# A change to a kernel

A Trainium2 kernel in Tile for eight cores. Each change is traced through the code before it is run; then its result is given, and at the end why.

## The inputs

From the reference program:

~~~python
kernel_name = 'mk_decoder_postln_d1_seqx_r4_56c701'
~~~

The reference program's inputs, by name, type and shape, before any split over the cores:

~~~text
x: bfloat16 [1, 2048, 256]
ctx_1024: bfloat16 [1, 1601, 256]
L0_attn_Wq: bfloat16 [64, 256]
L0_attn_Wk: bfloat16 [64, 256]
L0_attn_Wv: bfloat16 [64, 256]
L0_attn_Wo: bfloat16 [256, 64]
L0_xattn_Wq: bfloat16 [256, 1024]
L0_xattn_Wkv: bfloat16 [256, 2048]
L0_xattn_Wout: bfloat16 [1024, 256]
L0_xattn_bout: bfloat16 [256]
L0_ffn_w1_w: bfloat16 [1024, 256]
L0_ffn_w1_s: bfloat16 [1024]
L0_ffn_w2_w: bfloat16 [1024, 256]
L0_ffn_w2_s: bfloat16 [1024]
L0_ffn_h1_w: bfloat16 [1024, 1024]
L0_ffn_h1_s: bfloat16 [1024]
L0_ffn_h2_w: bfloat16 [1024, 1024]
L0_ffn_h2_s: bfloat16 [1024]
L0_ffn_w3_w: bfloat16 [256, 1024]
L0_ffn_w3_s: bfloat16 [256]
~~~

## The kernel

This version passes the check below.

~~~python
import numpy as np
import concourse.bass as bass
import concourse.tile as tile
from concourse import mybir
from concourse.expressions import smin
from concourse.libnrt import ArmIdentity, get_dma_mask_from_physical
BF = mybir.dt.bfloat16
F32 = mybir.dt.float32
AF = mybir.ActivationFunctionType
OP = mybir.AluOpType
ET = mybir.EngineType
AX = ("core_a", "core_b", "hbm")
NCTX = 1601
D = 256
H = 1024
ROWS = 256
CORES = 128
def _bf16(v):
    b = (int(np.float32(v).view(np.uint32)) + 0x8000) & 0xFFFF0000
    return float(np.uint32(b).view(np.float32))
EDEN = (_bf16(1e-6), _bf16(1e-6 - _bf16(1e-6)))
def input_shard_spec():
    return {"x": (None, AX, None), "L0_xattn_Wkv": (AX, None)}
def _table():
    t = np.zeros((8, 16), np.float32)
    for r in range(8):
        t[r, 0:8] = np.arange(8) < r
        t[r, 8] = -float(256 * r - min(256 * r, NCTX - 256))
        t[r, 9] = float(NCTX - 256 * r)
    return t
def kernel(tc, ins, outs):
    nc = tc.nc
    out = outs[0]
    x, ctx = ins["x"], ins["ctx_1024"]
    wq, wk, wv, wo = (ins["L0_attn_W" + c] for c in "qkvo")
    xwkv, xwout, xbout = ins["L0_xattn_Wkv"], ins["L0_xattn_Wout"], ins["L0_xattn_bout"]
    w1, w2, h1, h2, w3 = (ins["L0_ffn_%s_w" % n] for n in ("w1", "w2", "h1", "h2", "w3"))
    s1, s2, sh1, sh2, s3 = (ins["L0_ffn_%s_s" % n] for n in ("w1", "w2", "h1", "h2", "w3"))
    dep_sync = mybir.DependencyInfo(mybir.DependencyClass.Sync, mybir.DependencyReason.DATA)
    table = nc.inline_tensor(_table(), name="rank_table")
    with (
        tc.sbuf_pool(name="sb", bufs=1) as sb,
        tc.psum_pool(name="ps", bufs=1) as pp,
        tc.manual_schedule(engines={ET.PE, ET.Activation, ET.DVE, ET.Pool, ET.SP}),
    ):
        def bank(i, name, dt=F32):
            return pp.tile([128, 512 if dt == F32 else 1024], dt, name=name, tag="b%d" % i, bufs=1)
        def T(shape, dt, name, **kw):
            return sb.tile(shape, dt, name=name, **kw)
        def transpose(dst, src, n=128):
            nc.tensor.transpose(dst, src, ident[:, 0:n])
        dif = T([128, 2, ROWS], F32, "dif")
        nc.gpsimd.iota(dif[:], pattern=[[-128, 2], [1, ROWS]], base=0, channel_multiplier=-1,
                       allow_small_or_imprecise_dtypes=True)
        xo = T([128, 2, D], BF, "xo")
        nc.sync.dma_start(out=xo[:], in_=x[0].rearrange("(j p) d -> p j d", p=128))
        wn = T([128, 3, D], BF, "wn")
        for i, w in enumerate((wk, wv, wq)):
            nc.sync.dma_start(out=wn[0:64, i, :], in_=w[:, :])
        xwv = T([32, H], BF, "xwv")
        nc.gpsimd.dma_start(out=xwv[:], in_=xwkv[:, H : 2 * H])
        xwo = T([128, 8, D], BF, "xwo")
        def load_xwo(eng, a, b):
            eng.dma_start(out=xwo[:, a:b, :], in_=xwout[a * 128 : b * 128, :].rearrange("(b p) d -> p b d", p=128))
        load_xwo(nc.gpsimd, 0, 2)
        load_xwo(nc.gpsimd, 2, 4)
        load_xwo(nc.sync, 4, 8)
        won = T([128, 2, 128], BF, "won")
        nc.sync.dma_start(out=won[:, :, 0:64], in_=wo[:, :].rearrange("(j p) k -> p j k", p=128))
        win = [T([128, 8, D], BF, "win%d" % i) for i in range(2)]
        def load_win(i, a, b):
            return nc.sync.dma_start(out=win[i][:, a:b, :], in_=(w1, w2)[i][a * 128 : b * 128, :].rearrange(
                "(b p) d -> p b d", p=128))
        load_win(0, 0, 2)
        load_win(1, 0, 2)
        zt = T([128, 512], BF, "zt")
        nc.vector.memset(zt[:], 0.0)
        eps = T([128, 1], F32, "eps")
        nc.vector.memset(eps[:], 1e-5)
        junk = T([128, 1], F32, "junk")
        nc.scalar.activation(junk[:], eps[:], AF.Exp)
        pid = nc.scalar.partition_id()
        tab = T([128, 16], F32, "tab")
        nc.scalar.dma_start(out=tab[:], in_=table[bass.ds(pid, 1), :].to_broadcast([128, 16]))
        ctxa = T([128, 2, D], BF, "ctxa")
        nc.vector.memset(wn[64:128], 0.0)
        ident = T([128, 128], BF, "ident")
        nc.vector.tensor_scalar(ident[:], dif[:, 0, 0:128], 0.0, None, op0=OP.is_equal)
        kf = T([128, 2, 128], BF, "kf")
        nc.vector.memset(kf[:, :, 64:128], 0.0)
        vo = T([128, 2, 65], BF, "vo")
        nc.vector.memset(vo[:, :, 64:65], 1.0)
        c128 = T([128, 128], BF, "c128")
        nc.vector.memset(c128[:], 1.0 / 128)
        ones = T([128, 128], BF, "ones")
        nc.vector.memset(ones[:], 1.0)
        nc.vector.memset(won[:, :, 64:128], 0.0)
        xwvT = T([128, 384], BF, "xwvT")
        nc.vector.memset(xwvT[:, 256:384], 0.0)
        qT = T([128, ROWS], BF, "qT")
        nc.vector.memset(qT[64:128, :], 0.0)
        imask = T([128, 8, 128], BF, "imask")
        nc.vector.memset(imask[:], 0.0)
        ex = T([128, 8, 66], BF, "ex")
        nc.vector.memset(ex[64:128, :, :], 0.0)
        bo = T([128, D], BF, "bo")
        nc.vector.memset(bo[:], 0.0)
        scn = T([128, 128], BF, "scn")
        nc.vector.memset(scn[:], 0.0)
        woT = T([65, D + 1], BF, "woT")
        eden = T([128, D + 1], BF, "eden")
        tri = T([128, 128], BF, "tri")
        mhalf = T([128, 1], F32, "mhalf")
        nc.gpsimd.memset(mhalf[:], -0.5)
        nc.sync.dma_start(out=bo[0:1, :], in_=xbout[None, :])
        exc = T([128, 8, 2], BF, "exc")
        M = T([128, 2, D], BF, "M")
        every = [T([128, 8, D], BF, "every%d" % j) for j in range(2)]
        pw = bank(7, "pw")
        def warm(n, cols=128):
            for _ in range(n):
                nc.tensor.matmul(pw[:, 0:cols], zt[:, 0:128], zt[:, 0:cols], start=True, stop=True)
        with tc.collective(
            replica_groups=[list(range(8))], shared_outs=[ex[:], exc[:], M[:]], sems=3
        ) as cc:
            warm(4, 512)
            warm(1)
            xoT = T([128, 2, ROWS], BF, "xoT")
            wT = T([128, 3, 2, 64], BF, "wT")
            px_ = [bank(k, "px_%d" % k, BF) for k in range(2)]
            pwT = [bank(2 + i, "pwT%d" % i, BF) for i in range(3)]
            def wtrans(i):
                for k in range(2):
                    transpose(pwT[i][:, k * 64 : k * 64 + 64], wn[:, i, k * 128 : k * 128 + 128], 64)
                nc.scalar.copy(wT[:, i].rearrange("p k c -> p (k c)"), pwT[i][:, 0:128])
            for k in range(2):
                for j in range(2):
                    transpose(px_[k][:, j * 128 : j * 128 + 128], xo[:, j, k * 128 : k * 128 + 128])
                nc.vector.tensor_copy(xoT[:, k, :], px_[k][:, 0:256])
            wtrans(0)
            nc.scalar.dma_start(out=ctxa[:], in_=ctx[0, bass.ds(smin(pid * 256, NCTX - 256), 256), :].rearrange(
                "(j p) d -> p j d", p=128))
            warm(2, 176)
            wtrans(1)
            pk, pv = bank(5, "pk"), bank(6, "pv")
            for j in range(2):
                o = pk[:, j * 64 : j * 64 + 64]
                nc.tensor.matmul(o, c128[:], ones[:, 0:64], start=True, stop=False)
                for k in range(2):
                    nc.tensor.matmul(o, xoT[:, k, j * 128 : j * 128 + 128], wT[:, 0, k, :],
                                     start=False, stop=(k == 1))
            warm(1, 160)
            ke = T([128, 128], F32, "ke")
            nc.scalar.activation(ke[:], pk[:, 0:128], AF.Exp, bias=-1.0)
            for j in range(2):
                for k in range(2):
                    nc.tensor.matmul(pv[:, j * 64 : j * 64 + 64], xoT[:, k, j * 128 : j * 128 + 128],
                                     wT[:, 1, k, :], start=(k == 0), stop=(k == 1))
            nc.vector.memset(eden[:], 0.0)
            nc.vector.memset(eden[0:2, D : D + 1], EDEN[1])
            nc.vector.memset(eden[0:1, D : D + 1], EDEN[0])
            nc.vector.memset(woT[:], 0.0)
            nc.vector.memset(woT[64:65, D : D + 1], 1.0)
            nc.scalar.copy(vo[:, :, 0:64], pv[:, 0:128].rearrange("p (j c) -> p j c", j=2))
            nc.vector.scalar_tensor_tensor(kf[:, :, 0:64], ke[:].rearrange("p (j c) -> p j c", j=2), 1.0,
                                           pk[:, 0:128].rearrange("p (j c) -> p j c", j=2),
                                           op0=OP.min, op1=OP.max)
            wtrans(2)
            pxw = bank(3, "pxw", BF)
            for ib in range(8):
                nc.tensor.transpose(pxw[:, ib * 32 : ib * 32 + 32], xwv[:, ib * 128 : ib * 128 + 128],
                                    ident[0:32, 0:32])
            nc.scalar.copy(xwvT[:, 0:256], pxw[:, 0:256])
            pS = bank(2, "pS")
            for j in range(2):
                nc.tensor.matmul(pS[:, 0:65], kf[:, j, :], vo[:, j, :], start=(j == 0), stop=(j == 1))
            rm = T([128, 2], BF, "rm")
            nc.vector.tensor_scalar(rm[:], dif[:, :, 0], tab[:, 8:9], None, op0=OP.is_le)
            pay = T([64, 66], BF, "pay")
            nc.gpsimd.memset(pay[:], 0.0)
            paid = nc.vector.tensor_copy(pay[:, 0:65], pS[0:64, 0:65])
            nc.vector.tensor_scalar(tri[:], dif[:, 0, 0:128], 0.0, None, op0=OP.is_ge)
            sel = T([128, 2, ROWS], BF, "sel")
            nc.vector.tensor_scalar(sel[:], dif[:], tab[:, 8:9], None, op0=OP.is_equal)
            nc.gpsimd.tensor_tensor(imask[:, :, 0:64], ident[:, 0:64].unsqueeze(1).to_broadcast([128, 8, 64]),
                                    tab[:, 0:8].unsqueeze(2).to_broadcast([128, 8, 64]), op=OP.mult)
            cc.remote_dma_broadcast_einops(ex[0:64], pay[:], remote_sem=cc.sems[0], repeat="R p f -> S p R f")
            cc.wait_inc(cc.sems[0], 16, acquire=[ex[:]])
            def behind(load, inst):
                tc.add_manual_dep(load.ins, inst.ins.name, dep_sync, reason="the send goes first")
            pM = bank(3, "pM")
            def m_rows(bs):
                for ib in bs:
                    nc.tensor.matmul(pM[:, 0:256], xwvT[:, ib * 32 : ib * 32 + 128], xwo[:, ib, :],
                                     start=(ib == 0), stop=(ib == 7))
            pq = [bank(j, "pq%d" % j) for j in range(2)]
            qe = [T([64, 128], F32, "qe%d" % j) for j in range(2)]
            for j in range(2):
                o = pq[j][0:64, 0:128]
                nc.tensor.matmul(o, c128[:, 0:64], ones[:], start=True, stop=False)
                for k in range(2):
                    nc.tensor.matmul(o, wT[:, 2, k, :], xoT[:, k, j * 128 : j * 128 + 128],
                                     start=False, stop=(k == 1))
                nc.scalar.activation(qe[j][:], pq[j][0:64, 0:128], AF.Exp, bias=-1.0)
            nc.scalar.activation(junk[:], eps[:], AF.Sqrt)
            m_rows(range(0, 8))
            pkT = bank(4, "pkT", BF)
            for j in range(2):
                transpose(pkT[:, j * 128 : j * 128 + 128], kf[:, j, :])
            kT = T([128, ROWS], BF, "kT")
            for j in range(2):
                nc.vector.scalar_tensor_tensor(qT[0:64, j * 128 : j * 128 + 128], qe[j][:], 1.0,
                                               pq[j][0:64, 0:128], op0=OP.min, op1=OP.max)
            nc.vector.tensor_copy(kT[:], pkT[:, 0:256])
            mine = T([32, D], BF, "mine")
            mined = nc.vector.tensor_copy(mine[:], pM[0:32, 0:256])
            cc.remote_dma_broadcast_einops(M[:], mine[:], remote_sem=cc.sems[2],
                                           repeat="R (q b) d -> S (R q) b d", sizes={"b": 2})
            cc.wait_inc(cc.sems[2], 16, acquire=[M[:]])
            for i in range(2):
                behind(load_win(i, 2, 4), mined)
            for i, w in enumerate((s1, s2, sh1, sh2)):
                nc.sync.dma_start(out=scn[8 * i : 8 * i + 8, :], in_=w.rearrange("(b p) -> b p", p=128))
            cperm = ctxa[:].rearrange("p j (c b) -> p j b c", b=2)
            pc = bank(1, "pc")
            ctxT = T([128, 2, 2, ROWS], BF, "ctxT")
            def pc_mm(b):
                for j in range(2):
                    nc.tensor.matmul(pc[:, b * 256 : b * 256 + 256], cperm[:, j, b], sel[:, j, :],
                                     start=(j == 0), stop=(j == 1))
            psum_c = bank(6, "psum_c")
            for b in range(2):
                for j in range(2):
                    nc.tensor.matmul(psum_c[:, b : b + 1], cperm[:, j, b], rm[:, j : j + 1],
                                     start=(j == 0), stop=(j == 1))
            payc = T([128, 2], BF, "payc")
            nc.vector.tensor_copy(payc[:], psum_c[:, 0:2])
            cc.remote_dma_broadcast_einops(exc[:], payc[:], remote_sem=cc.sems[1], repeat="R p f -> S p R f")
            cc.wait_inc(cc.sems[1], 16, acquire=[exc[:]])
            thr = T([128, 1], F32, "thr")
            nc.vector.tensor_tensor(thr[:], tab[:, 9:10], dif[:, 0, 0:1], op=OP.add)
            late = T([128, ROWS], BF, "late")
            nc.gpsimd.tensor_scalar(late[:], dif[:, 0, :], thr[:], None, op0=OP.is_ge)
            pwo = bank(2, "pwo", BF)
            for j in range(2):
                transpose(pwo[:, j * 128 : j * 128 + 128], won[:, j, :])
            nc.vector.tensor_copy(woT[0:64, 0:D], pwo[0:64, 0:D])
            pa0, pa1 = bank(5, "pa0"), bank(0, "pa1")
            aT = T([128, 3, 128], BF, "aT")
            nc.tensor.matmul(pa0[:, 0:128], kT[:, 0:128], qT[:, 0:128], start=True, stop=True)
            nc.tensor.matmul(pa1[:, 0:128], kT[:, 0:128], qT[:, 128:256], start=True, stop=True)
            nc.tensor.matmul(pa1[:, 128:256], kT[:, 128:256], qT[:, 128:256], start=True, stop=True)
            nc.vector.tensor_tensor(aT[:, 0, :], pa0[:, 0:128], tri[:], op=OP.mult)
            pP = bank(4, "pP")
            for r in range(8):
                nc.tensor.matmul(pP[:, 0:65], imask[:, r, :], ex[:, r, 0:65], start=(r == 0), stop=(r == 7))
            S = T([128, 65], BF, "S")
            nc.vector.tensor_copy(S[:], pP[:, 0:65])
            nc.vector.tensor_copy(aT[:, 1, :], pa1[:, 0:128])
            nc.vector.tensor_tensor(aT[:, 2, :], pa1[:, 128:256], tri[:], op=OP.mult)
            pc_mm(0)
            pc_mm(1)
            nc.scalar.copy(ctxT[:, 0], pc[:, 0:512].rearrange("p (b s) -> p b s", b=2))
            banks_w = {(0, 0): 2, (1, 0): 1, (0, 1): 6, (1, 1): 5, (0, 2): 2, (1, 2): 1, (0, 3): 6, (1, 3): 5}
            w1T = T([128, 2, H], BF, "w1T")
            w2T = T([128, 2, H], BF, "w2T")
            def glu_weights(i, q, out_dve=False, by=nc.vector.tensor_copy):
                p = bank(banks_w[i, q], "pww", BF)
                for k in range(2):
                    for o in range(2):
                        transpose(p[:, k * 256 + o * 128 : k * 256 + o * 128 + 128],
                                  win[i][:, 2 * q + o, k * 128 : k * 128 + 128])
                args = (w1T, w2T)[i][:, :, q * 256 : q * 256 + 256], p[:, 0:512].rearrange("p (k o) -> p k o", k=2)
                if out_dve:
                    return lambda: by(*args)
                nc.scalar.copy(*args)
            pn = [bank((6, 5)[j], "pn%d" % j) for j in range(2)]
            po = [bank((4, 0)[j], "po%d" % j) for j in range(2)]
            def eden_mm(j):
                nc.tensor.matmul(po[j][:, 0 : D + 1], ones[:], eden[:], start=True, stop=False)
            nc.tensor.matmul(pn[0][0:65, 0:128], S[:], qT[:, 0:128], start=True, stop=False)
            nc.tensor.matmul(pn[0][0:65, 0:128], vo[:, 0, :], aT[:, 0, :], start=False, stop=True)
            eden_mm(0)
            glu_weights(0, 0)
            nc.tensor.matmul(pn[1][0:65, 0:128], S[:], qT[:, 128:256], start=True, stop=False)
            for t in range(2):
                nc.tensor.matmul(pn[1][0:65, 0:128], vo[:, t, :], aT[:, 1 + t, :], start=False, stop=(t == 1))
            meanT = T([128, 2], F32, "meanT")
            nT = [T([65, 128], BF, "nT%d" % j) for j in range(2)]
            eden_mm(1)
            for j in range(2):
                nc.vector.tensor_copy(nT[j][:], pn[j][0:65, 0:128])
                if j == 0:
                    nc.vector.tensor_reduce(meanT[:], exc[:].rearrange("p r c -> p c r"),
                                            axis=mybir.AxisListType.X, op=OP.add)
                nc.tensor.matmul(po[j][:, 0 : D + 1], nT[j][:], woT[:], start=False, stop=True)
        s3b = T([128, D], BF, "s3b")
        nc.sync.dma_start(out=s3b[:], in_=s3[None, :].to_broadcast([128, D]))
        h1T = T([128, 8, H], BF, "h1T")
        h2T = T([128, 8, H], BF, "h2T")
        w3T = T([128, 8, D], BF, "w3T")
        for w, wT_, a, b in ((w1, w1T, 512, 768), (w2, w2T, 512, 768), (w1, w1T, 768, 1024), (w2, w2T, 768, 1024),
                             (h1, h1T, 0, 256), (h1, h1T, 256, 512), (h1, h1T, 512, 1024),
                             (h2, h2T, 0, 512), (h2, h2T, 512, 1024)):
            nc.sync.dma_start_transpose(out=wT_[:, :, a:b], in_=w[a:b, :])
        nc.sync.dma_start_transpose(out=w3T[:], in_=w3[:, :])
        def mean_rows():
            for b in range(2):
                nc.gpsimd.tensor_scalar(ctxT[:, 1, b, :], late[:], meanT[:, b : b + 1], 1.0 / NCTX,
                                        op0=OP.mult, op1=OP.mult)
        x1 = [T([128, D], F32, "x1_%d" % j) for j in range(2)]
        z = [T([128, D], F32, "z%d" % j) for j in range(2)]
        x2 = T([128, 2, D], BF, "x2")
        x2T = T([128, 2, ROWS], BF, "x2T")
        e1, rs, sg, sg2, cv, v, g, av, mw = ([T([128, 1], F32, "%s%d" % (n, j)) for j in range(2)] for n in (
            "e1", "rs", "sg1", "sg2", "cv", "v", "g", "av", "mw"))
        mv, st = {}, {}
        def bn_st(src, tag):
            st[tag] = T([128, 6], F32, tag + "st")
            nc.vector.bn_stats(st[tag][:], src)
        def bn_ag(tag):
            mv[tag] = T([128, 2], F32, tag + "mv")
            nc.vector.bn_aggr(mv[tag][:], st[tag][:])
            return mv[tag][:, 1:2]
        def bn(src, tag, between=None):
            bn_st(src, tag)
            if between:
                between()
            return bn_ag(tag)
        def rsqrt_pool(dst, var, add):
            nc.vector.tensor_scalar(dst[:], var, add, None, op0=OP.add)
            nc.gpsimd.tensor_tensor(dst[:], dst[:], mhalf[:], op=OP.pow)
        def x1_(j):
            nc.vector.scalar_tensor_tensor(x1[j][:], xo[:, j, :], po[j][:, D : D + 1], po[j][:, 0:D],
                                           op0=OP.mult, op1=OP.add)
        def e1_(j):
            nc.scalar.activation(e1[j][:], po[j][:, D : D + 1], AF.Square, scale=float(np.sqrt(1e-5)))
        def px_stats(j):
            bn_st(px[j][:, 0:256], "p%d" % j)
            bn_ag("p%d" % j)
            nc.vector.tensor_scalar(g[j][:], mv["p%d" % j][:, 1:2], 1e-5, None, op0=OP.add)
        def sigma(j):
            nc.scalar.activation(sg[j][:], mv["a%d" % j][:, 1:2], AF.Sqrt, bias=e1[j][:])
            nc.scalar.activation(sg2[j][:], sg[j][:], AF.Copy, scale=2.0 / D)
        def cov(j):
            a = mv["a%d" % j]
            nc.vector.tensor_tensor(v[j][:], a[:, 1:2], e1[j][:], op=OP.add)
            nc.vector.scalar_tensor_tensor(z[j][:], x1[j][:], a[:, 0:1], px[j][:, 0:256], op0=OP.subtract,
                                           op1=OP.mult, accum_out=cv[j][:])
            nc.vector.scalar_tensor_tensor(av[j][:], v[j][:], g[j][:], a[:, 1:2], op0=OP.mult, op1=OP.add)
        def sigma2(j):
            nc.scalar.activation(rs[j][:], cv[j][:], AF.Sqrt, scale=sg2[j][:], bias=av[j][:])
            nc.scalar.activation(mw[j][:], mv["p%d" % j][:, 0:1], AF.Identity, scale=sg[j][:],
                                 bias=mv["a%d" % j][:, 0:1])
        def x2_(j):
            nc.vector.scalar_tensor_tensor(z[j][:], px[j][:, 0:256], sg[j][:], x1[j][:], op0=OP.mult, op1=OP.add)
            nc.vector.reciprocal(rs[j][:], rs[j][:])
            nc.vector.tensor_scalar(x2[:, j, :], z[j][:], mw[j][:], rs[j][:], op0=OP.subtract, op1=OP.mult)
        def x2T_(j, b, act):
            js = slice(j * 128, j * 128 + 128)
            pt = bank(b, "pt%d" % j, BF)
            for k in range(2):
                transpose(pt[:, k * 128 : k * 128 + 128], x2[:, j, k * 128 : k * 128 + 128])
            (nc.scalar.copy if act else nc.vector.tensor_copy)(x2T[:, :, js], pt[:, 0:256].rearrange("p (k s) -> p k s", k=2))
        px = [bank(3, "px0"), bank(4, "px1")]
        def px_mm(j, h):
            if h == 0:
                nc.tensor.matmul(px[j][:, 0:256], ones[:], bo[:], start=True, stop=False)
            for b in range(2):
                nc.tensor.matmul(px[j][:, 0:256], ctxT[:, h, b, j * 128 : j * 128 + 128], M[:, b, :],
                                 start=False, stop=(h == 1 and b == 1))
        mean_rows()
        px_mm(0, 0)
        px_mm(0, 1)
        px_stats(0)
        x1_(0)
        e1_(0)
        bn(x1[0][:], "a0")
        sigma(0)
        px_mm(1, 0)
        px_mm(1, 1)
        glu_weights(1, 0)
        cov(0)
        sigma2(0)
        glu_weights(0, 1)
        glu_weights(1, 1)
        psc = bank(2, "psc", BF)
        transpose(psc[:, 0:32], scn[:], 32)
        sc = T([128, 32], F32, "sc")
        nc.scalar.copy(sc[:], psc[:, 0:32])
        x2_(0)
        warm(6, 256)
        x2T_(0, 3, True)
        x1_(1)
        e1_(1)
        bn(x1[1][:], "a1")
        sigma(1)
        px_stats(1)
        cov(1)
        sigma2(1)
        nc.scalar.activation(junk[:], eps[:], AF.Silu)
        x2_(1)
        order = [0, 4, 2, 1, 6, 5, 3, 7]
        def nb():
            order.append(order.pop(0))
            return order[-1]
        ha = T([128, 8, ROWS], BF, "ha")
        hb = T([128, 8, ROWS], BF, "hb")
        hc = T([128, 8, ROWS], BF, "hc")
        def glu_mm(os, s, between=None):
            ps = [bank(nb(), "pg%d" % i) for i in range(2)]
            at = {o: slice(n * 128, n * 128 + 128) for n, o in enumerate(os)}
            for o in os:
                if between and o == os[-2]:
                    between()
                for p, wT_ in zip(ps, (w1T, w2T)):
                    for k in range(2):
                        nc.tensor.matmul(p[:, at[o]], wT_[:, k, o * 128 : o * 128 + 128],
                                         x2T[:, k, s], start=(k == 0), stop=(k == 1))
            def finish():
                for o in os:
                    sg = T([128, 128], F32, "sg", tag="sg", bufs=8)
                    nc.scalar.activation(sg[:], ps[0][:, at[o]], AF.Silu, scale=sc[:, o : o + 1])
                    nc.vector.scalar_tensor_tensor(ha[:, o, s], ps[1][:, at[o]], sc[:, 8 + o : 9 + o], sg[:],
                                                   op0=OP.mult, op1=OP.mult)
            return finish
        def hidden_mm(ph, wT_, src, o, s):
            for k in range(8):
                nc.tensor.matmul(ph, wT_[:, k, o * 128 : o * 128 + 128], src[:, k, s], start=(k == 0), stop=(k == 7))
        def hidden_out(ph, dst, so, o, s):
            nc.scalar.activation(dst[:, o, s], ph, AF.Gelu, scale=sc[:, so + o : so + o + 1])
        def hidden(wT_, src, dst, so, os, s):
            for o in os:
                ph = bank(nb(), "ph")[:, 0 : s.stop - s.start]
                hidden_mm(ph, wT_, src, o, s)
                hidden_out(ph, dst, so, o, s)
        def last(cc, j):
            py = bank(nb(), "py")[:, 0:256]
            nc.tensor.matmul(py, ident[:], x2[:, j, :], start=True, stop=False)
            for k in range(8):
                nc.tensor.matmul(py, hc[:, k, j * 128 : j * 128 + 128], w3T[:, k, :], start=False, stop=(k == 7))
            r3 = T([128, 1], F32, "r3%d" % j)
            var = bn(py, "c%d" % j)
            if j:
                nc.scalar.activation(r3[:], var, AF.Sqrt, bias=eps[:])
                nc.vector.reciprocal(r3[:], r3[:])
            else:
                rsqrt_pool(r3, var, 1e-5)
            y = every[j][:, 0, :] if j else T([128, D], BF, "y")[:]
            nc.vector.tensor_scalar(y, py, mv["c%d" % j][:, 0:1], r3[:], op0=OP.subtract, op1=OP.mult)
            if j == 0:
                cc.remote_dma_broadcast_einops(every[j][:], y, remote_sem=cc.sems[j], repeat="R p f -> S p R f")
                cc.wait_inc(cc.sems[j], 16, acquire=[every[j][:]])
            else:
                nc.scalar.dma_start(out=out[0].rearrange("(r j p) d -> j p r d", r=8, p=128)[j][:, 0, :], in_=y)
                gather(cc, cc.sems[j], every[j])
            rows = out[0].rearrange("(r j p) d -> j p r d", r=8, p=128)[j]
            if j == 0:
                nc.sync.dma_start(out=rows, in_=every[j][:])
            else:
                nc.sync.dma_start(out=rows[:, 1:8, :], in_=every[j][:, 1:8, :])
        def gather(cc, sem, dst):
            where = {ArmIdentity(k, n=CORES).logical: ArmIdentity(k, n=CORES).pa for k in range(CORES)}
            for arm in tc.SwitchCoreId([ET.Pool], n=CORES):
                rank = arm.logical % 8
                root = where[arm.logical - rank]
                if rank == 0:
                    peers = [where[arm.logical + r] for r in range(1, 8)]
                    cc.wait_inc(sem, sum(get_dma_mask_from_physical(p.phys, root.phys).bit_count() for p in peers),
                                acquire=[dst[:]])
                else:
                    cc.remote_dma(dst[:, rank, :], dst[:, 0, :], remote_sem=sem, pid=root.pnc, routing_id=root.rid,
                                  dma_engine_mask=get_dma_mask_from_physical(arm.pa.phys, root.phys))
        half = [slice(0, 128), slice(128, 256)]
        g0 = [glu_mm(range(4), half[0]), glu_mm(range(4, 8), half[0], lambda: x2T_(1, 7, False))]
        for g in range(2):
            g0[g]()
            g0.append(glu_mm(range(4 * g, 4 * g + 4), half[1]))
        for g in range(2):
            g0[2 + g]()
        hidden(h1T, ha, hb, 16, range(8), half[0])
        hidden(h1T, ha, hb, 16, range(8), half[1])
        nc.vector.memset(every[1][:, 1:8, :], 0.0)
        nc.vector.tensor_tensor(w3T[:], w3T[:], s3b[:].unsqueeze(1).to_broadcast([128, 8, D]), op=OP.mult)
        with tc.collective(
            replica_groups=[list(range(8))], shared_outs=[every[0][:], every[1][:]], sems=2
        ) as cc:
            hidden(h2T, hb, hc, 24, range(8), half[0])
            last(cc, 0)
            hidden(h2T, hb, hc, 24, range(8), half[1])
            nc.scalar.activation(junk[:], eps[:], AF.Sqrt)
            last(cc, 1)
~~~

## The check

Each version is built for the chip and then run in the instruction-level simulator with its race detector on. The run must end, and the outputs must be finite and agree with the reference within bounds. A version can fail by a data race, a semaphore race, a deadlock, NaN or inf, wrong values, a read of memory that it has not written, or a refusal by the build. The simulator fills memory that was never written with NaN and refuses most reads of bytes that still belong to an earlier tile. Tile gives a tile its slot at its first write; tiles of one tag take their slots in the order in which the code first writes them, while other ready work may be reordered; a deadlock over slots is found when the kernel is built.

## Change 1, to the kernel above

~~~diff
--- before.py
+++ after.py
@@ -171,11 +171,15 @@
                 nc.tensor.transpose(pxw[:, ib * 32 : ib * 32 + 32], xwv[:, ib * 128 : ib * 128 + 128],
                                     ident[0:32, 0:32])
             nc.scalar.copy(xwvT[:, 0:256], pxw[:, 0:256])
+            def behind(load, inst):
+                tc.add_manual_dep(load.ins, inst.ins.name, dep_sync, reason="the send goes first")
             pS = bank(2, "pS")
             for j in range(2):
                 nc.tensor.matmul(pS[:, 0:65], kf[:, j, :], vo[:, j, :], start=(j == 0), stop=(j == 1))
             rm = T([128, 2], BF, "rm")
             nc.vector.tensor_scalar(rm[:], dif[:, :, 0], tab[:, 8:9], None, op0=OP.is_le)
+            thr = T([128, 1], F32, "thr")
+            nc.vector.tensor_tensor(thr[:], tab[:, 9:10], dif[:, 0, 0:1], op=OP.add)
             pay = T([64, 66], BF, "pay")
             nc.gpsimd.memset(pay[:], 0.0)
             paid = nc.vector.tensor_copy(pay[:, 0:65], pS[0:64, 0:65])
@@ -186,8 +190,13 @@
                                     tab[:, 0:8].unsqueeze(2).to_broadcast([128, 8, 64]), op=OP.mult)
             cc.remote_dma_broadcast_einops(ex[0:64], pay[:], remote_sem=cc.sems[0], repeat="R p f -> S p R f")
             cc.wait_inc(cc.sems[0], 16, acquire=[ex[:]])
-            def behind(load, inst):
-                tc.add_manual_dep(load.ins, inst.ins.name, dep_sync, reason="the send goes first")
+            behind(load_win(0, 2, 4), paid)
+            load_win(1, 2, 4)
+            load_win(0, 4, 8)
+            for i, w in enumerate((s1, s2, sh1, sh2)):
+                nc.sync.dma_start(out=scn[8 * i : 8 * i + 8, :], in_=w.rearrange("(b p) -> b p", p=128))
+            late = T([128, ROWS], BF, "late")
+            nc.gpsimd.tensor_scalar(late[:], dif[:, 0, :], thr[:], None, op0=OP.is_ge)
             pM = bank(3, "pM")
             def m_rows(bs):
                 for ib in bs:
@@ -203,59 +212,55 @@
                                      start=False, stop=(k == 1))
                 nc.scalar.activation(qe[j][:], pq[j][0:64, 0:128], AF.Exp, bias=-1.0)
             nc.scalar.activation(junk[:], eps[:], AF.Sqrt)
-            m_rows(range(0, 8))
             pkT = bank(4, "pkT", BF)
             for j in range(2):
                 transpose(pkT[:, j * 128 : j * 128 + 128], kf[:, j, :])
+            cperm = ctxa[:].rearrange("p j (c b) -> p j b c", b=2)
+            m_rows(range(0, 4))
+            psum_c = bank(6, "psum_c")
+            for b in range(2):
+                for j in range(2):
+                    nc.tensor.matmul(psum_c[:, b : b + 1], cperm[:, j, b], rm[:, j : j + 1],
+                                     start=(j == 0), stop=(j == 1))
+            m_rows(range(4, 8))
             kT = T([128, ROWS], BF, "kT")
             for j in range(2):
                 nc.vector.scalar_tensor_tensor(qT[0:64, j * 128 : j * 128 + 128], qe[j][:], 1.0,
                                                pq[j][0:64, 0:128], op0=OP.min, op1=OP.max)
             nc.vector.tensor_copy(kT[:], pkT[:, 0:256])
+            payc = T([128, 2], BF, "payc")
+            nc.vector.tensor_copy(payc[:], psum_c[:, 0:2])
+            cc.remote_dma_broadcast_einops(exc[:], payc[:], remote_sem=cc.sems[1], repeat="R p f -> S p R f")
+            cc.wait_inc(cc.sems[1], 16, acquire=[exc[:]])
             mine = T([32, D], BF, "mine")
             mined = nc.vector.tensor_copy(mine[:], pM[0:32, 0:256])
             cc.remote_dma_broadcast_einops(M[:], mine[:], remote_sem=cc.sems[2],
                                            repeat="R (q b) d -> S (R q) b d", sizes={"b": 2})
             cc.wait_inc(cc.sems[2], 16, acquire=[M[:]])
-            for i in range(2):
-                behind(load_win(i, 2, 4), mined)
-            for i, w in enumerate((s1, s2, sh1, sh2)):
-                nc.sync.dma_start(out=scn[8 * i : 8 * i + 8, :], in_=w.rearrange("(b p) -> b p", p=128))
-            cperm = ctxa[:].rearrange("p j (c b) -> p j b c", b=2)
+            behind(load_win(1, 4, 8), mined)
             pc = bank(1, "pc")
             ctxT = T([128, 2, 2, ROWS], BF, "ctxT")
             def pc_mm(b):
                 for j in range(2):
                     nc.tensor.matmul(pc[:, b * 256 : b * 256 + 256], cperm[:, j, b], sel[:, j, :],
                                      start=(j == 0), stop=(j == 1))
-            psum_c = bank(6, "psum_c")
-            for b in range(2):
-                for j in range(2):
-                    nc.tensor.matmul(psum_c[:, b : b + 1], cperm[:, j, b], rm[:, j : j + 1],
-                                     start=(j == 0), stop=(j == 1))
-            payc = T([128, 2], BF, "payc")
-            nc.vector.tensor_copy(payc[:], psum_c[:, 0:2])
-            cc.remote_dma_broadcast_einops(exc[:], payc[:], remote_sem=cc.sems[1], repeat="R p f -> S p R f")
-            cc.wait_inc(cc.sems[1], 16, acquire=[exc[:]])
-            thr = T([128, 1], F32, "thr")
-            nc.vector.tensor_tensor(thr[:], tab[:, 9:10], dif[:, 0, 0:1], op=OP.add)
-            late = T([128, ROWS], BF, "late")
-            nc.gpsimd.tensor_scalar(late[:], dif[:, 0, :], thr[:], None, op0=OP.is_ge)
-            pwo = bank(2, "pwo", BF)
-            for j in range(2):
-                transpose(pwo[:, j * 128 : j * 128 + 128], won[:, j, :])
-            nc.vector.tensor_copy(woT[0:64, 0:D], pwo[0:64, 0:D])
             pa0, pa1 = bank(5, "pa0"), bank(0, "pa1")
             aT = T([128, 3, 128], BF, "aT")
             nc.tensor.matmul(pa0[:, 0:128], kT[:, 0:128], qT[:, 0:128], start=True, stop=True)
             nc.tensor.matmul(pa1[:, 0:128], kT[:, 0:128], qT[:, 128:256], start=True, stop=True)
             nc.tensor.matmul(pa1[:, 128:256], kT[:, 128:256], qT[:, 128:256], start=True, stop=True)
+            pwo = bank(2, "pwo", BF)
+            for j in range(2):
+                transpose(pwo[:, j * 128 : j * 128 + 128], won[:, j, :])
+            nc.vector.tensor_copy(woT[0:64, 0:D], pwo[0:64, 0:D])
             nc.vector.tensor_tensor(aT[:, 0, :], pa0[:, 0:128], tri[:], op=OP.mult)
             pP = bank(4, "pP")
             for r in range(8):
                 nc.tensor.matmul(pP[:, 0:65], imask[:, r, :], ex[:, r, 0:65], start=(r == 0), stop=(r == 7))
             S = T([128, 65], BF, "S")
             nc.vector.tensor_copy(S[:], pP[:, 0:65])
+            meanT = T([128, 2], F32, "meanT")
+            nc.vector.tensor_reduce(meanT[:], exc[:].rearrange("p r c -> p c r"), axis=mybir.AxisListType.X, op=OP.add)
             nc.vector.tensor_copy(aT[:, 1, :], pa1[:, 0:128])
             nc.vector.tensor_tensor(aT[:, 2, :], pa1[:, 128:256], tri[:], op=OP.mult)
             pc_mm(0)
@@ -285,25 +290,20 @@
             nc.tensor.matmul(pn[1][0:65, 0:128], S[:], qT[:, 128:256], start=True, stop=False)
             for t in range(2):
                 nc.tensor.matmul(pn[1][0:65, 0:128], vo[:, t, :], aT[:, 1 + t, :], start=False, stop=(t == 1))
-            meanT = T([128, 2], F32, "meanT")
             nT = [T([65, 128], BF, "nT%d" % j) for j in range(2)]
             eden_mm(1)
             for j in range(2):
                 nc.vector.tensor_copy(nT[j][:], pn[j][0:65, 0:128])
-                if j == 0:
-                    nc.vector.tensor_reduce(meanT[:], exc[:].rearrange("p r c -> p c r"),
-                                            axis=mybir.AxisListType.X, op=OP.add)
                 nc.tensor.matmul(po[j][:, 0 : D + 1], nT[j][:], woT[:], start=False, stop=True)
-        s3b = T([128, D], BF, "s3b")
-        nc.sync.dma_start(out=s3b[:], in_=s3[None, :].to_broadcast([128, D]))
         h1T = T([128, 8, H], BF, "h1T")
         h2T = T([128, 8, H], BF, "h2T")
         w3T = T([128, 8, D], BF, "w3T")
-        for w, wT_, a, b in ((w1, w1T, 512, 768), (w2, w2T, 512, 768), (w1, w1T, 768, 1024), (w2, w2T, 768, 1024),
-                             (h1, h1T, 0, 256), (h1, h1T, 256, 512), (h1, h1T, 512, 1024),
+        for w, wT_, a, b in ((h1, h1T, 0, 256), (h1, h1T, 256, 512), (h1, h1T, 512, 1024),
                              (h2, h2T, 0, 512), (h2, h2T, 512, 1024)):
             nc.sync.dma_start_transpose(out=wT_[:, :, a:b], in_=w[a:b, :])
         nc.sync.dma_start_transpose(out=w3T[:], in_=w3[:, :])
+        s3b = T([128, D], BF, "s3b")
+        nc.sync.dma_start(out=s3b[:], in_=s3[None, :].to_broadcast([128, D]))
         def mean_rows():
             for b in range(2):
                 nc.gpsimd.tensor_scalar(ctxT[:, 1, b, :], late[:], meanT[:, b : b + 1], 1.0 / NCTX,
@@ -335,23 +335,20 @@
                                            op0=OP.mult, op1=OP.add)
         def e1_(j):
             nc.scalar.activation(e1[j][:], po[j][:, D : D + 1], AF.Square, scale=float(np.sqrt(1e-5)))
-        def px_stats(j):
-            bn_st(px[j][:, 0:256], "p%d" % j)
-            bn_ag("p%d" % j)
-            nc.vector.tensor_scalar(g[j][:], mv["p%d" % j][:, 1:2], 1e-5, None, op0=OP.add)
         def sigma(j):
             nc.scalar.activation(sg[j][:], mv["a%d" % j][:, 1:2], AF.Sqrt, bias=e1[j][:])
             nc.scalar.activation(sg2[j][:], sg[j][:], AF.Copy, scale=2.0 / D)
         def cov(j):
             a = mv["a%d" % j]
+            nc.vector.tensor_scalar(g[j][:], mv["p%d" % j][:, 1:2], 1e-5, None, op0=OP.add)
             nc.vector.tensor_tensor(v[j][:], a[:, 1:2], e1[j][:], op=OP.add)
             nc.vector.scalar_tensor_tensor(z[j][:], x1[j][:], a[:, 0:1], px[j][:, 0:256], op0=OP.subtract,
                                            op1=OP.mult, accum_out=cv[j][:])
             nc.vector.scalar_tensor_tensor(av[j][:], v[j][:], g[j][:], a[:, 1:2], op0=OP.mult, op1=OP.add)
         def sigma2(j):
-            nc.scalar.activation(rs[j][:], cv[j][:], AF.Sqrt, scale=sg2[j][:], bias=av[j][:])
             nc.scalar.activation(mw[j][:], mv["p%d" % j][:, 0:1], AF.Identity, scale=sg[j][:],
                                  bias=mv["a%d" % j][:, 0:1])
+            nc.scalar.activation(rs[j][:], cv[j][:], AF.Sqrt, scale=sg2[j][:], bias=av[j][:])
         def x2_(j):
             nc.vector.scalar_tensor_tensor(z[j][:], px[j][:, 0:256], sg[j][:], x1[j][:], op0=OP.mult, op1=OP.add)
             nc.vector.reciprocal(rs[j][:], rs[j][:])
@@ -369,37 +366,48 @@
             for b in range(2):
                 nc.tensor.matmul(px[j][:, 0:256], ctxT[:, h, b, j * 128 : j * 128 + 128], M[:, b, :],
                                  start=False, stop=(h == 1 and b == 1))
+        def stats(j):
+            bn_st(px[j][:, 0:256], "p%d" % j)
+            bn_st(x1[j][:], "a%d" % j)
+            bn_ag("p%d" % j)
+            bn_ag("a%d" % j)
         mean_rows()
         px_mm(0, 0)
         px_mm(0, 1)
-        px_stats(0)
         x1_(0)
         e1_(0)
-        bn(x1[0][:], "a0")
+        stats(0)
+        glu_weights(1, 0)
         sigma(0)
+        glu_weights(0, 1)
         px_mm(1, 0)
         px_mm(1, 1)
-        glu_weights(1, 0)
         cov(0)
         sigma2(0)
-        glu_weights(0, 1)
         glu_weights(1, 1)
-        psc = bank(2, "psc", BF)
+        x2_(0)
+        out02 = glu_weights(0, 2, True, nc.scalar.copy)
+        out12 = glu_weights(1, 2, True, nc.scalar.copy)
+        out03 = glu_weights(0, 3, True, nc.scalar.copy)
+        out13 = glu_weights(1, 3, True, nc.vector.tensor_copy)
+        warm(2, 256)
+        x2T_(0, 3, True)
+        psc = bank(7, "psc", BF)
         transpose(psc[:, 0:32], scn[:], 32)
         sc = T([128, 32], F32, "sc")
         nc.scalar.copy(sc[:], psc[:, 0:32])
-        x2_(0)
-        warm(6, 256)
-        x2T_(0, 3, True)
+        out02()
         x1_(1)
         e1_(1)
-        bn(x1[1][:], "a1")
+        stats(1)
         sigma(1)
-        px_stats(1)
+        out12()
         cov(1)
         sigma2(1)
         nc.scalar.activation(junk[:], eps[:], AF.Silu)
+        out03()
         x2_(1)
+        out13()
         order = [0, 4, 2, 1, 6, 5, 3, 7]
         def nb():
             order.append(order.pop(0))
~~~

### Trace

1. The hunks, in order.
 - (a) `behind` is defined earlier; `thr` moves before `pay`, on DVE.
 - (b) After the `ex` send come `load_win(0, 2, 4)` behind `paid`, `load_win(1, 2, 4)`, `load_win(0, 4, 8)`, four `scn` loads, and `late` on Pool.
 - (c) `pkT` (bank 4) goes before `m_rows`. `m_rows` (`pM`, bank 3) is split 0-4 and 4-8 around the `psum_c` matmuls (bank 6). The `payc`/`exc` send (`sems[1]`) goes before the `M` send (`sems[2]`). `load_win(1, 4, 8)` goes behind `mined`. `pwo` (bank 2) goes after the `pa` matmuls; `meanT` moves up.
 - (d) Transposing DMAs for `w1T`/`w2T` columns 512-1024 disappear; `s3b` moves later.
 - (e) `px_stats` gives way to `stats`; `g` goes into `cov`; `mw` goes before `rs`.
 - (f) The tail is reordered. Four deferred `glu_weights` use banks 2, 1, 6, 5; `psc` goes from bank 2 to bank 7; `warm(6, 256)` becomes `warm(2, 256)`.

2. Hunks (a) and (b), operands. `thr` adds `tab[:, 9:10]` (loaded through the ACT queue) and `dif[:, 0, 0:1]` (Pool iota). Both are SBUF tiles starting at partition 0, so the quadrant hazard of two-input Vector instructions does not arise. `late` reads `dif` and `thr` on Pool; all is in SBUF, so Pool's lack of PSUM access does not matter. `thr` is emitted before `late`, and the dependency is tracked. Legal and written.

3. Hunk (b), loads. Is every block of `win` written before a transpose reads it? `win[0]` receives 0:2, 2:4, 4:8. `win[1]` receives 0:2, 2:4 and, after `mined`, 4:8. `glu_weights(i, q)` reads blocks `2 * q + o`: q=0 gives 0,1; q=1 gives 2,3; q=2 gives 4,5; q=3 gives 6,7. All 8 blocks of both are covered.
 Can the SP queue stall for ever on `paid`? `paid` copies `pS`, which needs `kf`, `vo`, `xoT` and `wT`. These come from `xo` and `wn`, loaded earlier on SP. `mined` needs `pM`, hence `xwo` and `xwv`, whose loads also precede it. `scn` was zeroed by DVE near the start. No edge points forward.

4. Hunk (c), PE and the banks. First-write sequences:
 - Bank 4: `pwT2`, `pkT`, `pP`, `po0`, `px1`.
 - Bank 3: `pwT1`, `pxw`, `pM`, `px0`, `pt0`.
 - Bank 6: `pv`, `psum_c`, `pn0`, then `pww`.
 - Bank 2: `pwT0`, `pS`, `pwo`, then `pww`.
 Does the interrupted `pM` group lose its partial sum? The Trainium skill's PSUM page says a `first_mm` clears bits only in its own 2 KiB bank. `psum_c` starts in bank 6 and `pM` is in bank 3, so ib=4..7 still accumulate onto ib=0..3. Inside bank 6, column b=1's start comes after column 0's two matmuls finished, and clearing bits leaves data, so column 0 stays. The sum survives.
 `psum_c` reads `cperm` (defined just above), `ctxa` (DMA issued on ACT after `wtrans(0)`) and `rm` (DVE, before `paid`).

5. Hunk (c), collectives. Send order becomes `sems[0]`, `sems[1]`, `sems[2]`, each with its own semaphore and a wait of 16. Could reordering close a cycle across cores? Suppose each `wait_inc` blocks Pool. `ex` is sent from local data only, so every core passes wait 0. `payc` depends on local `ctxa` and `rm`, so `exc` is sent by all and wait 1 passes. `mine` depends on local `pM`, so wait 2 passes. DVE emits `payc` and then `mined` before the `meanT` reduce that reads `exc`, so DVE blocking on `exc` cannot hold back a send. `late`, between on Pool, needs only `thr`. Each semaphore still has one kind of increment and one wait. No cycle.

6. Hunk (c), `pwo` and `meanT`. `woT[0:64, 0:D]` is copied from `pwo` on DVE before the `po` matmuls read `woT`, and after its `memset`. `meanT` is written after the `acquire` of `exc` and before `mean_rows` reads it on Pool. `pwo` enters bank 2 after `paid` read `pS`; `glu_weights(0, 0)` enters after the `woT` copy. Both in order.

7. Hunk (d). Who writes `w1T[:, :, 512:1024]` now? q=2 writes 512:768 and q=3 writes 768:1024, for both i. In PSUM column `k*256 + o*128` holds block k of weight rows `(2q+o)*128..`; the rearrange `p (k o) -> p k o` with k=2 gives [128, 2, 256], matching the destination. This is the same indexing as q=0, and `x2T[:, k]` holds features `k*128..`, so contraction matches. The transposing DMAs left are all on SP, one stream. `s3b` is still loaded before the `w3T` multiply.

8. Hunk (e). `stats(j)` fills `st` and `mv` for "p" and "a"; `x1_(j)` precedes each call. `sigma(j)` reads `mv["a"]` and `e1`; `cov` computes `g` from `mv["p"]` before `av` uses it. `mw` reads `sg` and both means; `rs` reads `cv`, `sg2`, `av`. Is the name `g` rebound before `cov(1)`? `for g in range(2)` comes much later, after the last `cov`. No remaining call of `px_stats` appears.

9. Hunk (f), PE against ACT. PE order: `px0`, (1,0), (0,1), `px1`, (1,1), (0,2), (1,2), (0,3), (1,3), `warm`, `pt0`, `psc`. ACT order: `e1(0)`, copy (1,0), `sigma(0)`, copy (0,1), `sigma2(0)`, copy (1,1), copy `pt0`, copy `psc`, out02, `e1(1)`, `sigma(1)`, out12, `sigma2(1)`, Silu, out03.
 - (1,0) takes bank 1 once ACT has copied `pc`. `px1` needs bank 4, that is `po0`'s readers `x1_(0)` and `e1_(0)`; both precede.
 - (0,2) needs copy (0,0); (1,2) needs copy (1,0); (0,3) needs copy (0,1); (1,3) needs copy (1,1). The last sits behind `sigma2(0)`, which needs DVE `cov(0)`, `px0` and `x1[0]`, all earlier on PE.
 - `pt0` needs bank 3, freed by DVE `x2_(0)`, which waits only for `rs` and `mw`.
 No wait looks ahead.

10. Deferred outs against the GLU phase. `nb()` yields 0, 4, then 2, 1, then 6, 5, then 3, 7. The first `glu_mm` takes 0 (`po1`, read by `x1_(1)`, `e1_(1)`) and 4 (`px1`, last read by `x2_(1)`), and needs only o=0..3, columns below 512. The second takes 2 and 1, freed by `out02` and `out12`, and reads columns 512-1024, needing all four outs. Those are emitted earlier; `out13` on DVE follows `x2_(1)`, which needs no later PE work. The third takes 6 and 5, freed by `out03` and `out13`. All four lambdas are called, so nothing in `w1T` or `w2T` remains unwritten.

11. Bank 7. Does `psc` displace `pw` while it is still used? `warm(2, 256)` is the last `warm` call and precedes the `psc` transpose. `psc` is copied to `sc` by ACT, then `x2T_(1, 7)` writes `pt1`, then `nb()` gives 7 for the fourth pair. The slot passes `pw`, `psc`, `pt1`, `pg1` in code order. `psc` reads `scn[:]`, zeroed whole and loaded in rows 0-31. Space: no SBUF tile is added.

12. Weighing. No fault was met. The riskiest new access is the read of `w1T`/`w2T` columns 512-1024 from deferred copies whose banks are reused by the GLU. It is closed by `out02()`, `out12()`, `out03()`, `out13()`, all emitted before the first `glu_mm` and depending only on earlier PE work. The forecast is a pass; the residual doubt lies in unseen collective and manual-dependency code.

Verdict before the run: it passes the check (chance of passing: 90 in 100).

### Result

The version passed the check.

## Why change 1 passed

A near version deadlocked:

~~~text
concourse.bass_interp.DeadlockException: Deadlock detected!
Tile pww_450 (needed by I-451, InstMatmult from kernel.py::51) is waiting for a slot of tag 'b2' of pool 'ps' (bufs=1); all of that tag's slots are held by psc_444.
If the tiles on a line above must be live at the same time, raise bufs= for their tag or give some of them another tag.
Core 0, ins I-452, InstMatmult from kernel.py::51 deadlocked waiting for instruction I-451, InstMatmult from kernel.py::51 to start in instruction I-452
Core 0, ins I-453, InstMatmult from kernel.py::51 deadlocked waiting for instruction I-452, InstMatmult from kernel.py::51 to start in instruction I-453
~~~

From that version to this one:

~~~diff
--- before.py
+++ after.py
@@ -386,7 +386,4 @@
         sigma2(0)
         glu_weights(1, 1)
-        psc = bank(2, "psc", BF)
-        transpose(psc[:, 0:32], scn[:], 32)
-        sc = T([128, 32], F32, "sc")
         x2_(0)
         out02 = glu_weights(0, 2, True, nc.scalar.copy)
@@ -396,4 +393,7 @@
         warm(2, 256)
         x2T_(0, 3, True)
+        psc = bank(7, "psc", BF)
+        transpose(psc[:, 0:32], scn[:], 32)
+        sc = T([128, 32], F32, "sc")
         nc.scalar.copy(sc[:], psc[:, 0:32])
         out02()
~~~

The place most easily broken is bank 2 around `out02 = glu_weights(0, 2, True, nc.scalar.copy)`. The pool has bufs=1, so this `pww` gets its slot only after the previous tile of tag `b2` has been read for the last time.

In the near version that tile was `psc`, transposed before `x2_(0)`. Its only reader, `nc.scalar.copy(sc[:], psc[:, 0:32])`, stood on ACT after the copy in `x2T_(0, 3, True)`. That copy needs PE transposes written after the `(0, 2)` transposes. PE waited for `psc` to be freed, and the freeing copy waited for later PE work: a cycle. The message gives the PE side: `pww_450` waits for `b2`, held by `psc_444`; the ACT side is read from the code.

Here `psc = bank(7, "psc", BF)` is transposed after `x2T_(0, 3, True)`. The tenant of bank 2 before `(0, 2)` is the `pww` of `glu_weights(0, 0)`, whose ACT copy comes earlier. Bank 7 is free because `warm(2, 256)` is the last use of `pw`.

The deciding rule, slots handed over in first-write order and held until the last reader, comes from the check's text and the message; the queue order is the code's.

On a chip. No chip run of this version is shown, and a pass in the simulator leaves that open.

The trace in hindsight. The forecast was right. Step 9 decided it by listing both queues, with "(0,2) needs copy (0,0)" and the `psc` copy after `pt0`; step 11 closed bank 7. Step 12 named the deferred copies as riskiest, whereas the near version broke on `psc` in bank 2.

Three false statements, none changing a conclusion. Step 5: "needs only `thr`"; `late` also reads `dif`. Step 9: "which waits only for `rs` and `mw`"; `x2_(0)` also reads `px[0]`, `sg[0]` and `x1[0]`, all produced earlier. Step 9 also says "all earlier on PE" of `cov(0)`, `px0` and `x1[0]`; only the matmuls of `px0` run on PE, while `cov(0)` and `x1[0]` are DVE work whose PE inputs come earlier.

Step 5 supposed that `wait_inc` blocks Pool, a guess: by default it executes nothing, and later accesses of the acquired buffers wait. The pass settles the doubt about collective and manual-dependency code for the simulator.

To carry over. When PSUM tiles in single-slot tags are reordered under a manual schedule, check that the last reader of each bank's outgoing tile does not sit, on its own engine, behind work that needs matmuls or transposes issued after the next tile's first write.
